# A change to a kernel

A Trainium2 kernel in raw Bass. Each change is traced through the code before it is run; then its result is given, and at the end why.

## The inputs

From the reference program:

~~~python
kernel_name = 'mk_xattn_ffn_d4_seqx_r8_6f2d93'
~~~

The reference program's inputs, by name, type and shape:

~~~text
x: float32 [1, 1024, 128]
ctx_1024: float32 [1, 6404, 128]
mask_BxSxS2_bf1: bool [1, 1024, 6404]
L0_xattn_Wq: float32 [128, 128]
L0_xattn_bq: float32 [128]
L0_xattn_Wk: float32 [128, 128]
L0_xattn_bk: float32 [128]
L0_xattn_Wv: float32 [128, 128]
L0_xattn_bv: float32 [128]
L0_xattn_Wo: float32 [128, 128]
L0_xattn_bo: float32 [128]
L0_ffn_w_gate: float32 [128, 8]
L0_ffn_c_fc: float32 [8, 128, 384]
L0_ffn_c_proj: float32 [8, 192, 128]
L1_xattn_W_q: float32 [128, 128]
L1_xattn_b_q: float32 [128]
L1_xattn_W_k: float32 [128, 128]
L1_xattn_b_k: float32 [128]
L1_xattn_W_v: float32 [128, 128]
L1_xattn_b_v: float32 [128]
L1_xattn_W_out: float32 [128, 128]
L1_xattn_b_out: float32 [128]
L1_ffn_norm_w: float32 [128]
L1_ffn_router_w: float32 [128, 8]
L1_ffn_w1: float32 [8, 128, 256]
L1_ffn_w3: float32 [8, 128, 256]
L1_ffn_w2: float32 [8, 256, 128]
L2_xattn_Wq: float32 [128, 128]
L2_xattn_Wk: float32 [128, 128]
L2_xattn_Wv: float32 [128, 128]
L2_xattn_Wo: float32 [128, 128]
L2_ffn_router_w: float32 [128, 8]
L2_ffn_router_b: float32 [8]
L2_ffn_expert_up: float32 [8, 512, 128]
L2_ffn_expert_down: float32 [8, 128, 512]
L3_xattn_W_q: float32 [128, 128]
L3_xattn_b_q: float32 [128]
L3_xattn_W_k: float32 [128, 128]
L3_xattn_b_k: float32 [128]
L3_xattn_W_v: float32 [128, 128]
L3_xattn_b_v: float32 [128]
L3_xattn_W_o: float32 [128, 128]
L3_xattn_b_o: float32 [128]
L3_ffn_Wr: float32 [8, 128]
L3_ffn_br: float32 [8]
L3_ffn_Wl1: float32 [8, 128, 512]
L3_ffn_bl1: float32 [8, 512]
L3_ffn_Wl2: float32 [8, 256, 128]
L3_ffn_bl2: float32 [8, 128]
L3_ffn_biases_N: float32 [8]
~~~

## The kernel

This version passes the check below. Parts that the changes do not touch are left out, as marked.

~~~python
from contextlib import ExitStack
import concourse.bass as bass
from concourse import mybir
ALU = mybir.AluOpType
ACT = mybir.ActivationFunctionType
AX = mybir.AxisListType
F32 = mybir.dt.float32
F16 = mybir.dt.float16
U32 = mybir.dt.uint32
U16 = mybir.dt.uint16
U8 = mybir.dt.uint8
I32 = mybir.dt.int32
P = 128
D = 128
T = 1024
NT = T // P
KEYS = 6404
HEADS, DH = 16, 8
HG = 4
NG = HEADS // HG
ROWS = P // HG
QB = 512
NQB = T // QB
QT = QB // P
KT = -(-KEYS // P)
CH = 512
NCH = -(-KEYS // CH)
VC = DH + 1
M_ROW = 3 * DH
M_SCALE = 64.0
SCALE = float(DH) ** -0.5
E = 8
EU = 4
CAPACITY = 512
MASKED = 32768.0
M_LEAST = -16384.0
FOLD = 4
PIECES = 16
CTX_PIECES = [(0, 2), (2, 6), (6, 10), (10, NCH)]
RING = 4
SIDE = 3
EARLY = 2
V_EARLY, MASK_EARLY = 5, 4
V_NORM, V_LOGITS = 6, 2
LAG = 1
FFN = [dict(fs=96, nk=2, gated=True, act=ACT.Silu, loops=1, alpha=1.0, beta=0.0),
       dict(fs=128, nk=2, gated=True, act=ACT.Silu, loops=2, alpha=1e-9, beta=1.0),
       dict(fs=128, nk=4, gated=False, act=ACT.Gelu, loops=1, alpha=1.0, beta=0.0),
       dict(fs=128, nk=2, gated=True, act=ACT.Silu, loops=1, alpha=0.0, beta=1.0)]
def keys_of(kt):
    return min(P, KEYS - kt * P)
def chunk_of(c):
    return min(CH, KEYS - c * CH)
class Count:
    def __init__(self, handle):
        self.handle, self.n = handle, 0
    def by(self, instruction, step=1):
        instruction.then_inc(self.handle, step)
        self.n += step
        return self.n
def build(nc, A, out):
    ctx = ExitStack()
    with ctx:
        def sb(name, shape, dt=F32):
            return ctx.enter_context(nc.sbuf_tensor(name, shape, dt))
        pe, act, dve, pool, sp = nc.tensor, nc.scalar, nc.vector, nc.gpsimd, nc.sync
        S = ctx.enter_context(nc.psum_tensor("scores", [P, 4, CH], F32))
        MX = ctx.enter_context(nc.psum_tensor("side", [P, SIDE, CH], F32))
        AV = ctx.enter_context(nc.psum_tensor("av", [P, CH], F32))
        MISC = MX[:, 2, :]
        ctxT = sb("ctxT", [P, KEYS])
        xs = sb("xs", [P, NT, D])
        xn = sb("xn", [P, NT, D])
        xnT = sb("xnT", [P, T])
        sq = sb("sq", [P, NT, D])
        stat = sb("stat", [P, 4, NT])
        KA = sb("KA", [P, KEYS], F16)
        KB = sb("KB", [P, KEYS], F16)
        V_all = sb("V_all", [P, KT, HEADS, VC])
        Vst = sb("Vst", [P, KT, HG, VC])
        Qst = sb("Qst", [P, NG, T], F16)
        QPa = sb("QPa", [P, HG, QB], F16)
        QPb = sb("QPb", [P, HG, QB], F16)
        prob = sb("prob", [P, RING, 2 * QB])
        kb32 = sb("kb32", [P, 2, CH])
        hi16 = sb("hi16", [P, 2, CH], F16)
        mpart = sb("mpart", [P, QT, HG, NCH])
        folds = prob[:].rearrange("p r c -> p (r c)").bitcast(F16).rearrange("p (u j c) -> p u j c", u=2, j=FOLD)
        mm = sb("mm", [P, QT, HG])
        Mx = sb("Mx", [P, QT, HG, ROWS])
        oS = sb("oS", [P, QB])
        rden = sb("rden", [P, QT, HG])
        o_tok = sb("o_tok", [P, NT, D])
        cst = sb("cst", [P, 3])
        ident = sb("ident", [P, P])
        upper = sb("upper", [P, P])
        ones = sb("ones", [P, P])
        iota = sb("iota", [P, E])
        aw = [dict(q=sb(f"Wq{i}", [P, NG, P]), k=sb(f"Wk{i}", [P, P]), v=sb(f"Wv{i}", [P, P]),
                   o=sb(f"Wo{i}", [P, P]), b=sb(f"bq{i}", [P, NG]), bk=sb(f"bk{i}", [P, 1]), r=sb(f"bvo{i}", [P, 2, P]))
# ... lines 101 to 103 left out
        kparts = nc.dram_tensor("kparts", [2, 2, P, KEYS], F16, kind="Internal").ap()
# ... lines 105 to 137 left out
        r1 = sb("r1", [P, 3, NT])
        names = ["seq", "score", "exp", "av", "mxs", "mxr", "qproj", "qsplit", "qstack", "kproj", "kcopy", "ksplit", "kput0", "kput1", "kget", "qready", "ostore",
                 "vstage", "avout", "otr", "dvs", "mtr", "proj", "evac", "stack", "h", "hact", "hready",
                 "y", "yread", "cur", "cwcur", "mload0", "mload1", "mload2", "mload3", "mconv0", "mconv1", "msum",
                 "pair", "copied", "folded"]
        handles = [ctx.enter_context(nc.semaphore("s_" + n)) for n in names]
        sem = {n: Count(h) for n, h in zip(names, handles)}
        cleared = range(min(h.num for h in handles), max(h.num for h in handles) + 1)
        assert len(cleared) == len(handles)
        d_const = Count(ctx.enter_context(nc.semaphore("d_const")))
        d_ctx = [Count(ctx.enter_context(nc.semaphore(f"d_ctx{i}"))) for i in range(len(CTX_PIECES))]
        d_stack = [Count(ctx.enter_context(nc.semaphore(f"d_stack{i}"))) for i in range(4)]
        d_attn = [Count(ctx.enter_context(nc.semaphore(f"d_attn{i}"))) for i in range(4)]
        d_ffn = [Count(ctx.enter_context(nc.semaphore(f"d_ffn{i}"))) for i in range(4)]
        d_out = Count(ctx.enter_context(nc.semaphore("d_out")))
        mask_n, mask_read = [0, 0], {}
        side = {"n": 0, "bank": 0, "read": {}}
        def side_bank(only=None):
            side["bank"] = b = side["n"] % SIDE if only is None else only
            side["n"] += 1
            wait(pe, *side["read"].get(b, ("seq", 0)))
            return MX[:, b, :]
        def side_read(name):
            side["read"][side["bank"]] = (name, sem[name].n)
        def barrier():
            nc.all_engine_barrier(sems_to_clear=cleared)
            for c in sem.values():
                c.n = 0
            mask_n[:] = [0, 0]
            mask_read.clear()
            side.update(n=0, read={})
        def wait(eng, name, value=None):
            value = sem[name].n if value is None else value
            if value > 0:
                eng.wait_ge(sem[name].handle, value)
        def after(eng):
            wait(eng, "seq")
            return eng
        def step(instruction):
            sem["seq"].by(instruction)
        def load_attn(l):
            w = aw[l % 2]
            for dst, src in ((w["q"], A[f"Wq{l}"]), (w["k"], A[f"Wk{l}"]), (w["v"], A[f"Wv{l}"]),
                             (w["o"], A[f"Wo{l}"]), (w["b"], A[f"bq{l}"]), (w["bk"], A[f"bk{l}"])):
                d_attn[l].by(sp.dma_start(dst[:], src), 16)
            d_attn[l].by(sp.dma_start(w["r"][:], A[f"bvo{l}"].partition_broadcast(P)), 16)
        def load_ffn(l):
            f = FFN[l]
            nin = f["fs"] * f["nk"] * (2 if f["gated"] else 1)
            d_ffn[l].by(sp.dma_start(Fin[:, :, 0:nin], A[f"Fin{l}"]), 16)
            d_ffn[l].by(sp.dma_start(Fout[0:f["fs"], :, 0:f["nk"], :], A[f"Fout{l}"]), 16)
# ... lines 189 to 196 left out
        def loaded(eng, c):
            eng.wait_ge(c.handle, c.n)
        for dst, src in ((xs, A["x"].rearrange("(t p) d -> p t d", p=P)), (cst, A["cst"]),
                         (ident, A["ident"]), (upper, A["upper"]), (ones, A["ones"])):
            d_const.by(sp.dma_start(dst[:], src), 16)
        d_const.by(sp.dma_start(iota[:], A["iota"].partition_broadcast(P)), 16)
        load_attn(0)
# ... lines 204 to 207 left out
        for buf in (QPa, QPb):
            pool.memset(buf[:].rearrange("p h q -> p (h q)").bitcast(F32), 0.0)
        pool.memset(V_all[:, :, :, DH:VC], 1.0)
        dve.memset(Mx[:], 0.0)
        dve.memset(KA[:].bitcast(F32), 0.0)
        barrier()
        def broadcast(ap, shape):
            return ap.broadcast_to(shape)
        def norm(dst, src, eps, centre=True, weight=None):
            full = [P, NT, D]
            cur = src
            if centre:
                step(after(dve).tensor_reduce(stat[:, 0, :], src[:], AX.X, ALU.add))
                step(after(dve).tensor_scalar(stat[:, 1, :], stat[:, 0, :], 1.0 / D, None, ALU.mult))
                step(after(dve).tensor_tensor(dst[:], src[:], broadcast(stat[:, 1, :].unsqueeze(2), full), ALU.subtract))
                cur = dst
            step(after(dve).tensor_tensor(sq[:], cur[:], cur[:], ALU.mult))
            step(after(dve).tensor_reduce(stat[:, 2, :], sq[:], AX.X, ALU.add))
            step(after(dve).tensor_scalar(stat[:, 1, :], stat[:, 2, :], 1.0 / D, eps, ALU.mult, ALU.add))
            step(after(act).activation(stat[:, 2, :], stat[:, 1, :], ACT.Sqrt))
            step(after(dve).reciprocal(stat[:, 3, :], stat[:, 2, :]))
            step(after(dve).tensor_tensor(dst[:], cur[:], broadcast(stat[:, 3, :].unsqueeze(2), full), ALU.mult))
            if weight is not None:
                step(after(dve).tensor_tensor(dst[:], dst[:], broadcast(weight[:].unsqueeze(1), full), ALU.mult))
        def transpose_tiles(dst, tile_of):
            for b in range(NQB):
                after(pe)
                for t in range(QT):
                    last = pe.transpose(S[:, b, t * P:(t + 1) * P], tile_of(b * QT + t), ident[:])
                step(last)
            step(after(act).activation(dst[:, 0:CH], S[:, 0, :], ACT.Copy))
            step(after(dve).tensor_copy(dst[:, CH:T], S[:, 1, :]))
        def stack_q(l, i):
            g, qb = i // NQB, i % NQB
            cols = slice(qb * QB, (qb + 1) * QB)
            psum = side_bank()
            sem["qproj"].by(pe.matmul(psum, aw[l % 2]["q"][:, g, :], xnT[:, cols], start=True, stop=True))
            wait(act, "qproj")
            wait(act, "qstack", i - 1)
            act.activation(hi16[:, i % 2, :], psum, ACT.Identity, bias=bq[:, 1, g:g + 1], scale=gamma)
            sem["qsplit"].by(act.activation(kb32[:, i % 2, :], psum, ACT.Identity, bias=bq[:, 0, g:g + 1], scale=beta))
            side_read("qsplit")
            wait(dve, "qsplit")
            sem["qstack"].by(dve.tensor_tensor(Qst[:, g, cols], kb32[:, i % 2, :], hi16[:, i % 2, :], ALU.add))
        def project_k(l, c, sub, only):
            w = chunk_of(c)
            cols = slice(c * CH, c * CH + w)
            slot, used = c % 2, 32 * (c // 2)
            bias = aw[l % 2]["bk"][:]
            bank = side_bank(only)[:, 0:w]
            sem["kproj"].by(pe.matmul(bank, aw[l % 2]["k"][:], ctxT[:, cols], start=True, stop=True))
            wait(act, "kproj")
            wait(act, f"kput{slot}", used)
            wait(act, "ksplit", c - 1)
            act.activation(hi16[:, slot, 0:w], bank, ACT.Identity, bias=bias)
            sem["kcopy"].by(act.activation(kb32[:, slot, 0:w], bank, ACT.Identity, bias=bias))
            side_read("kcopy")
            wait(sub, "kcopy")
            wait(sub, f"kput{slot}", used)
            sem["ksplit"].by(sub.tensor_tensor(lo16[:, slot, 0:w], kb32[:, slot, 0:w], hi16[:, slot, 0:w], ALU.subtract))
            wait(sp, "kcopy")
            wait(sp, "ksplit")
            for part, buf in enumerate((hi16, lo16)):
                sem[f"kput{slot}"].by(sp.dma_start(kparts[l % 2, part, :, cols], buf[:, slot, 0:w]), 16)
        def project_first_k():
            parts = (KB[:], prob[:].rearrange("p r c -> p (r c)").bitcast(F16)[:, 0:KEYS])
            bias = aw[0]["bk"][:]
            for d, (a, b) in zip(d_ctx, CTX_PIECES):
                loaded(pe, d)
                for c in range(a, b):
                    w = chunk_of(c)
                    cols = slice(c * CH, c * CH + w)
                    bank = side_bank()[:, 0:w]
                    sem["kproj"].by(pe.matmul(bank, aw[0]["k"][:], ctxT[:, cols], start=True, stop=True))
                    wait(act, "kproj")
                    wait(act, "ksplit", c - 1)
                    act.activation(parts[0][:, cols], bank, ACT.Identity, bias=bias)
                    sem["kcopy"].by(act.activation(kb32[:, c % 2, 0:w], bank, ACT.Identity, bias=bias))
                    side_read("kcopy")
                    wait(dve, "kcopy")
                    sem["ksplit"].by(dve.tensor_tensor(parts[1][:, cols], kb32[:, c % 2, 0:w], parts[0][:, cols],
                                                       ALU.subtract))
                wait(sp, "kcopy")
                wait(sp, "ksplit")
                cols = slice(a * CH, min(b * CH, KEYS))
                for part in range(2):
                    sem["kput0"].by(sp.dma_start(kparts[0, part, :, cols], parts[part][:, cols]), 16)
            put_k()
        def put_k():
            wait(sp, "kput0")
            wait(sp, "kput1")
        def get_stack(dst, l, g, count):
            for h in range(HG):
                for block, part in enumerate((0, 0, 1)):
                    row = ROWS * h + DH * block
                    count.by(sp.dma_start(dst[row:row + DH, :], kparts[l % 2, part, bass.ds(g * HG * DH + h * DH, DH), :]), 16)
        def mask_tile(kind, src, n, w):
            i = mask_n[kind]
            mask_n[kind] += 1
            slot = i % 2
            load, conv = f"mload{2 * kind + slot}", f"mconv{kind}"
            wait(sp, conv, i - 1)
            sem[load].by(sp.dma_start(m8[0:n, kind, slot, 0:w], src), 16)
            wait(pool, load)
            wait(pool, *mask_read.get((kind, slot), ("seq", 0)))
            sem[conv].by(pool.tensor_scalar(m16[0:n, kind, slot, 0:w], m8[0:n, kind, slot, 0:w], 1.0, MASKED,
                                            ALU.subtract, ALU.mult))
            wait(pe, conv)
            return m16[0:n, kind, slot, 0:w]
        def read_by(kind, name):
            mask_read[kind, (mask_n[kind] - 1) % 2] = (name, sem[name].n)
        ITEMS = [(qt, c, h) for qt in range(QT) for c in range(NCH) for h in range(HG)]
        def max_product(i, K, QPn, qb, masked, tile):
            qt, c, h = ITEMS[i]
            w = chunk_of(c)
            if masked and h == 0:
                first = (qb * QT + qt) * P
                tile[0] = mask_tile(1, A["mask"][first:first + P, c * CH:c * CH + w], P, w)
            bank = side_bank()[:, 0:w]
            ins = pe.matmul(bank, QPn[:, h, qt * P:(qt + 1) * P], K[:, c * CH:c * CH + w],
                            start=True, stop=not masked)
            if masked:
                ins = pe.matmul(bank, bigI[:], tile[0], start=False, stop=True)
            sem["mxs"].by(ins)
            if masked:
                read_by(1, "mxs")
            wait(dve, "mxs")
            sem["mxr"].by(dve.tensor_reduce(mpart[:, qt, h, c:c + 1], bank, AX.X, ALU.max))
            side_read("mxr")
        def phase(l, probs, ready_q, K, QP, nxt, kprep, pending, store_o, ring, qb, masked):
            softmax = l != 2
            pairs, only = (2, None) if softmax and nxt is not None else (3, SIDE - 1)
            first_score = sem["exp"].n
            items = []
            if nxt is not None and softmax:
                items = ITEMS
            mtile = [None]
            done = 0
            group_done = {}
            def max_item(i):
                if i == 0:
                    wait(pe, "qready", nxt[3])
                    wait(pe, "kget", nxt[2])
                max_product(i, nxt[0], nxt[1], 1 - qb, masked, mtile)
            mask16 = {}
            def scores(kt, half):
                n = keys_of(kt)
                if masked and half == 0:
                    mask16["tile"] = mask_tile(0, A["maskT"][kt * P:kt * P + n, qb * QB:(qb + 1) * QB], n, QB)
                r = ring["n"]
                ring["n"] += 1
                wait(pe, "exp", r - pairs + 1 if r >= first_score + pairs else first_score)
                if pairs == 3 and r % pairs == 2:
                    for b in range(2):
                        wait(pe, *side["read"].pop(b, ("seq", 0)))
                pair = S[:, 2 * (r % pairs):2 * (r % pairs) + 2, :] if r % pairs < 2 else MX[:, 0:2, :]
                if kt == 0 and half == 0:
                    wait(pe, "qready", ready_q)
                for i in range(2):
                    bank = pair[0:n, i, :]
                    ins = pe.matmul(bank, K[:, kt * P:kt * P + n], QP[:, 2 * half + i, :], start=True, stop=not masked)
                    if masked:
                        ins = pe.matmul(bank, bigI[0:n, 0:n], mask16["tile"], start=False, stop=True)
                sem["score"].by(ins)
                if masked:
                    read_by(0, "score")
                wait(act, "score")
                wait(act, "av", ring["owner"][r % RING])
                sem["exp"].by(act.activation(
                    probs[0:n, r % RING, :], pair[0:n].rearrange("p a b -> p (a b)"),
                    ACT.Exp if softmax else ACT.Sigmoid, scale=SCALE))
                group_done[2 * kt + half] = (sem["exp"].n, r)
            def attend(kt):
                n = keys_of(kt)
                wait(pe, "exp", group_done[2 * kt + 1][0])
                if kt == 0:
                    wait(pe, "avout")
                    wait(pe, "vstage")
                for h in range(HG):
                    slot = group_done[2 * kt + h // 2][1] % RING
                    ins = pe.matmul(AV[ROWS * h:ROWS * h + VC, :], Vst[0:n, kt, h, :],
                                    probs[0:n, slot, (h % 2) * QB:(h % 2) * QB + QB],
                                    start=kt == 0, stop=kt == KT - 1)
                sem["av"].by(ins)
                for half in range(2):
                    ring["owner"][group_done[2 * kt + half][1] % RING] = sem["av"].n
            def maxima(upto):
                nonlocal done
                while done < len(items) and done * (KT - EARLY) * 4 < len(items) * upto:
                    max_item(done)
                    done += 1
            for kt in range(KT + LAG):
                if kt < KT:
                    scores(kt, 0)
                    maxima(4 * kt + 2)
                    scores(kt, 1)
                    maxima(4 * kt + 3)
                    if kt == LAG - 1:
                        for p in pending:
                            p()
                        pending.clear()
                if kt >= LAG:
                    attend(kt - LAG)
                if kt < KT:
                    maxima(4 * kt + 4)
                if kprep and kt >= 3 and (kt - 3) % 3 == 0 and (kt - 3) // 3 < NCH:
                    project_k(l + 1, (kt - 3) // 3, pool, only)
                if kt == KT - EARLY and items:
                    finish_max(nxt[1], masked)
            def output():
                wait(act, "av", av_end)
                wait(act, "otr")
                sem["avout"].by(act.activation(oS[:], AV[:], ACT.Copy))
                wait(pe, "avout")
                bank = side_bank(only)
                for qt in range(QT):
                    ins = pe.transpose(bank[:, qt * P:(qt + 1) * P], oS[:, qt * P:(qt + 1) * P], ident[:])
                sem["otr"].by(ins)
                wait(dve, "otr")
                o = bank.rearrange("p (q h c) -> p q h c", q=QT, h=HG)
                dst = store_o()
                if softmax:
                    wait(dve, "ostore")
                    if masked:
                        sem["dvs"].by(dve.tensor_scalar(rden[:], o[:, :, :, DH], 1e-30, None, ALU.max))
                        wait(dve, "dvs")
                        sem["dvs"].by(dve.reciprocal(rden[:], rden[:]))
                    else:
                        sem["dvs"].by(dve.reciprocal(rden[:], o[:, :, :, DH]))
                    wait(dve, "dvs")
                    sem["ostore"].by(dve.tensor_tensor(dst, o[:, :, :, 0:DH],
                                                         broadcast(rden[:].unsqueeze(3), [P, QT, HG, DH]), ALU.mult))
                else:
                    sem["ostore"].by(dve.tensor_copy(dst, o[:, :, :, 0:DH]))
                side_read("ostore")
            av_end = sem["av"].n
            pending.append(output)
        def finish_max(QPn, masked):
            wait(dve, "mxr")
            sem["dvs"].by(dve.tensor_reduce(mm[:], mpart[:], AX.X, ALU.max))
            wait(dve, "dvs")
            wait(dve, "mtr")
            if masked:
                sem["dvs"].by(dve.tensor_scalar(mm[:], mm[:], M_LEAST * M_SCALE, None, ALU.max))
                wait(dve, "dvs")
            sem["dvs"].by(dve.tensor_scalar(Mx[:, :, :, M_ROW], mm[:], -1.0 / M_SCALE, None, ALU.mult))
            wait(pe, "dvs")
            bank = side_bank()
            for qt in range(QT):
                ins = pe.transpose(bank[:, qt * P:(qt + 1) * P], Mx[:, qt, :, :].rearrange("p h r -> p (h r)"), ident[:])
            sem["mtr"].by(ins)
            wait(dve, "mtr")
            wait(dve, "mxs")
            for h in range(HG):
                rows = slice(ROWS * h, ROWS * h + ROWS)
                sem["qready"].by(dve.tensor_tensor(QPn[rows, h, :], QPn[rows, h, :], bank[rows, :], ALU.add))
            side_read("qready")
        def fill(QPn, g, qb):
            flat = Qst[:].rearrange("p g t -> p (g t)")
            for h in range(HG):
                rows = slice(ROWS * h, ROWS * h + ROWS)
                sem["qready"].by(dve.tensor_copy(QPn[rows, h, :], flat[rows, bass.ds(g * T + qb * QB, QB)]))
        def stage_v(g):
            src = V_all[:].rearrange("p k h c -> p k (h c)")
            dst = Vst[:].rearrange("p k h c -> p k (h c)")
            w = HG * VC
            full = KT - 1
            pool.tensor_copy(dst[:, 0:full, :], src[:, 0:full, bass.ds(g * w, w)])
            n = keys_of(full)
            sem["vstage"].by(pool.tensor_copy(dst[0:n, full, :], src[0:n, full, bass.ds(g * w, w)]))
        def group(l, g, last, masked=False):
            ring = {"n": 0, "owner": [0] * RING}
            pending = []
            stage_v(g)
            if last and l < 3:
                for eng in (pe, act):
                    loaded(eng, d_attn[l + 1])
            if not last:
                get_stack(KB, l, g + 1, sem["kget"])
            fill(QPb, g, 1)
            q1 = sem["qready"].n
            def store(qb):
                def at():
                    return o_tok[:, qb * QT:(qb + 1) * QT, bass.ds(g * ROWS, ROWS)].rearrange("p q (h c) -> p q h c", h=HG)
                return at
            phase(l, prob, 0, KA, QPa, (KA, QPb, 0, q1), last and l < 3, pending, store(0), ring, 0, masked)
            ready = sem["qready"].n
            nxt = None
            if not last:
                wait(dve, "score")
                fill(QPa, g + 1, 0)
                nxt = (KB, QPa, sem["kget"].n, sem["qready"].n)
            phase(l, prob, ready, KA, QPb, nxt, False, pending, store(1), ring, 1, masked)
            for p in pending:
                p()
            if not last:
                wait(dve, "score")
                wait(dve, "kget")
                step(dve.tensor_copy(KA[:], KB[:]))
            elif l < 3:
                put_k()
            barrier()
        VJ = -(-KT // 4)
        def project_v(l, j, only=None):
            bank = side_bank(only)
            tiles = range(4 * j, min(4 * j + 4, KT))
            for kt in tiles:
                n = keys_of(kt)
                ins = pe.matmul(bank[0:n, (kt % 4) * P:(kt % 4 + 1) * P], ctxT[:, kt * P:kt * P + n],
                                aw[l % 2]["v"][:], start=True, stop=True)
            sem["proj"].by(ins)
            wait(act, "proj")
            for part in ([t for t in tiles if keys_of(t) == P], [t for t in tiles if keys_of(t) < P]):
                if part:
                    a, k, n = part[0], len(part), keys_of(part[0])
                    src = bank[0:n, (a % 4) * P:(a % 4 + k) * P].rearrange("p (k h c) -> p k h c", k=k, h=HEADS)
                    sem["evac"].by(act.activation(V_all[0:n, a:a + k, :, 0:DH], src, ACT.Copy))
            side_read("evac")
        def first_max(masked):
            tile = [None]
            wait(pe, "qready")
            for i in range(len(ITEMS)):
                max_product(i, KA, QPa, 0, masked, tile)
            finish_max(QPa, masked)
        def open_layer(l, extra):
            wait(pe, "qready")
            steps = []
            def fold(step_, *operands):
                wait(dve, "folded")
                sem["folded"].by(step_(*operands))
            def folds_of(u, qt, h, copied):
                buf = folds[:, u % 2]
                def halves(x, width):
                    return lambda: fold(dve.tensor_tensor, x[:, 0:width], x[:, 0:width], x[:, width:2 * width], ALU.max)
                flat = buf.rearrange("p j c -> p (j c)")
                w = FOLD * CH
                def first():
                    wait(dve, "copied", copied)
                    halves(flat, w)()
                todo = [first]
                while w > CH // 2:
                    w //= 2
                    todo.append(halves(flat, w))
                todo.append(lambda: fold(dve.tensor_reduce, mpart[:, qt, h, 0:2 * FOLD],
                                         flat[:, 0:w].rearrange("p (a b) -> p a b", a=2 * FOLD), AX.X, ALU.max))
                return todo
            folded = []
            for u, (qt, h) in enumerate((qt, h) for qt in range(QT) for h in range(HG)):
                if l == 0 and V_EARLY <= u + V_EARLY < VJ:
                    project_v(l, u + V_EARLY)
                if 0 < u < NG * NQB:
                    stack_q(l, u)
                for x in extra[u]:
                    x()
                for j in range(FOLD):
# ... lines 563 to 565 left out
                    for i in range(2):
                        c = 2 * j + i
                        ins = pe.matmul(pair[:, i, :], QPa[:, h, qt * P:(qt + 1) * P], KA[:, c * CH:(c + 1) * CH],
                                        start=True, stop=True)
                    sem["pair"].by(ins)
                    wait(act, "pair")
                    if u >= 2 and j == 0:
                        wait(act, "folded", folded[u - 2])
                    sem["copied"].by(act.activation(folds[:, u % 2, j, :], pair.rearrange("p a b -> p (a b)"), ACT.Copy,
                                                    scale=1.0 / M_SCALE))
                    if steps:
                        steps.pop(0)()
                    max_product((qt * NCH + 2 * FOLD + j) * HG + h, KA, QPa, 0, False, None)
                for c in range(3 * FOLD, NCH):
# ... lines 580 to 582 left out
                if u:
                    folded.append(sem["folded"].n)
                steps = folds_of(u, qt, h, sem["copied"].n)
            for x in steps:
# ... lines 587 to 591 left out
        def groups(l, masked):
            with nc.Fori(0, NG - 1) as g:
                group(l, g, False, masked)
            group(l, NG - 1, True, masked)
        MASK_N = KEYS * T // P // 2 // PIECES
        assert MASK_N * 2 * PIECES * P == KEYS * T and 257 * MASK_N < 1 << 24
        def sum_mask(i):
            flat = A["mask"].rearrange("(p r) k -> p (r k)", p=P)
            both = Vst[:].rearrange("p k h c -> p (k h c)").bitcast(U16)
            first = (i % 2) * (MASK_N + MASK_N % 2)
            buf = both[:, first:first + MASK_N]
            wait(sp, "msum", i - 1)
            sem[f"mload{i % 2}"].by(sp.dma_start(buf.bitcast(U8), flat[:, 2 * i * MASK_N:2 * (i + 1) * MASK_N]), 16)
            wait(act, f"mload{i % 2}")
            sem["msum"].by(act.activation(buf, buf, ACT.Copy, accum_out=msum[:, i:i + 1]))
        def count_mask():
            wait(dve, "msum")
            sem["dvs"].by(dve.tensor_reduce(mflag[:, 0:1], msum[:], AX.X, ALU.min))
            wait(dve, "dvs")
            sem["dvs"].by(dve.tensor_scalar(mflag[:, 1:2], mflag[:, 0:1], 257.0 * MASK_N, None, ALU.is_ge))
            wait(pe, "dvs")
            bank = side_bank()
            sem["msum"].by(pe.matmul(bank[:, 0:1], ones[:], mflag[:, 1:2], start=True, stop=True))
            wait(dve, "msum")
            sem["ostore"].by(dve.tensor_copy(mcount[:], bank[:, 0:1]))
            side_read("ostore")
        def masked_groups():
            step(after(dve).tensor_scalar(bigI[:], ident[:], MASKED, None, ALU.mult))
            fill(QPa, 0, 0)
            for t in range(NT):
# ... lines 622 to 624 left out
                wait(dve, "mload0")
                sem["msum"].by(dve.tensor_reduce(rowany[:, t:t + 1], u8, AX.X, ALU.max))
            barrier()
            first_max(True)
            barrier()
            groups(0, True)
            for kt in range(KT):
                n = keys_of(kt)
                last = pe.matmul(MISC[:, 0:HEADS * VC], ones[0:n, :], V_all[0:n, kt, :, :].rearrange("p h c -> p (h c)"),
                                 start=kt == 0, stop=kt == KT - 1)
            step(last)
            mean = MISC[:, 0:HEADS * VC].rearrange("p (h c) -> p h c", h=HEADS)[:, :, 0:DH]
            step(after(dve).tensor_scalar(vmean[:].rearrange("p (h c) -> p h c", h=HEADS), mean, 1.0 / KEYS, None, ALU.mult))
# ... lines 638 to 642 left out
        def attention(l):
            w = aw[l % 2]
            norm(xn, xs, 1e-5)
            transpose_tiles(xnT, lambda t: xn[:, t, :])
            for eng in (pe, act, dve, pool):
                loaded(eng, d_attn[l])
            for j, factor in enumerate((beta, gamma)):
# ... lines 650 to 662 left out
            if l == 0:
                for j in range(V_EARLY):
                    project_v(0, j)
                for i in range(MASK_EARLY):
                    sum_mask(i)
            for eng in (pe, dve):
                loaded(eng, d_stack[l])
            for t in range(QT):
                last = pe.matmul(AV[:, t * P:(t + 1) * P], zeros[:], zeros[:], start=True, stop=True)
            sem["proj"].by(last)
            wait(dve, "qstack")
            fill(QPa, 0, 0)
            if l != 2:
                open_layer(l, [[lambda i=i: sum_mask(i)] if l == 0 and i >= MASK_EARLY else [] for i in range(PIECES)])
            else:
                for i in range(1, NG * NQB):
                    stack_q(l, i)
# ... lines 680 to 682 left out
            if l == 0:
# ... lines 684 to 686 left out
                with nc.Else():
                    masked_groups()
            else:
                groups(l, False)
            if l != 2:
                step(after(dve).tensor_tensor(o_tok[:], o_tok[:], broadcast(w["r"][:, 0, :].unsqueeze(1), [P, NT, D]), ALU.add))
            transpose_tiles(xnT, lambda t: o_tok[:, t, :])
            for b in range(NQB):
                after(pe)
                for t in range(QT):
                    tt = b * QT + t
                    last = pe.matmul(MX[:, b, t * P:(t + 1) * P], xnT[:, tt * P:(tt + 1) * P], w["o"][:],
                                     start=True, stop=True)
                step(last)
            for b in range(NQB):
                src = MX[:, b, :].rearrange("p (t d) -> p t d", d=D)
                part = xs[:, b * QT:(b + 1) * QT, :]
                step(after(dve).tensor_tensor(part, part, src, ALU.add))
            step(after(dve).tensor_tensor(xs[:], xs[:], broadcast(w["r"][:, 1, :].unsqueeze(1), [P, NT, D]), ALU.add))
            barrier()
        def route(l, beside):
            f = FFN[l]
            full = [P, NT, E]
            L = MISC[:, 0:NT * E].rearrange("p (t e) -> p t e", e=E)
            after(pe)
            for t in range(NT):
                last = pe.matmul(L[:, t, :], xnT[:, t * P:(t + 1) * P], Wg[:], start=True, stop=True)
            step(last)
            logits = sem["seq"].n
            for x in beside[:V_LOGITS]:
                x()
            wait(dve, "seq", logits)
            if l >= 2:
                step(after(dve).tensor_tensor(lg[:], L, broadcast(rbias[:, 0, :].unsqueeze(1), full), ALU.add))
            else:
                step(after(dve).tensor_copy(lg[:], L))
            by = lg
            if l == 3:
                step(after(dve).tensor_tensor(sel[:], lg[:], broadcast(rbias[:, 1, :].unsqueeze(1), full), ALU.add))
                by = sel
            after(dve)
            for t in range(NT):
                last = dve.max(top[:, t, :], by[:, t, :])
            step(last)
            after(dve)
            for t in range(NT):
                last = dve.max_index(idx[:, t, :], top[:, t, :], by[:, t, :])
            step(last)
            step(after(dve).tensor_copy(idf[:, :, 0:2], idx[:, :, 0:2]))
            io = broadcast(iota[:].unsqueeze(1), full)
            step(after(dve).tensor_tensor(msk[:], io, broadcast(idf[:, :, 0:1], full), ALU.is_equal))
            step(after(dve).tensor_tensor(t1[:], io, broadcast(idf[:, :, 1:2], full), ALU.is_equal))
            step(after(dve).tensor_tensor(msk[:], msk[:], t1[:], ALU.add))
            step(after(dve).tensor_reduce(r1[:, 0, :], lg[:], AX.X, ALU.max))
            step(after(dve).tensor_tensor(t1[:], lg[:], broadcast(r1[:, 0, :].unsqueeze(2), full), ALU.subtract))
            step(after(act).activation(t2[:], t1[:], ACT.Exp))
            for x in beside[V_LOGITS:]:
# ... lines 744 to 750 left out
            if l == 0:
# ... lines 752 to 759 left out
                step(after(dve).tensor_tensor(t1[:], t1[:], t2[:], ALU.mult))
            step(after(dve).tensor_tensor(cw[:], t1[:], broadcast(r1[:, 1, :].unsqueeze(2), full), ALU.mult))
        def experts(l, four):
            f = FFN[l]
            fs, nk, gated = f["fs"], f["nk"], f["gated"]
            nin = fs * nk * (2 if gated else 1)
            flat = Fin[:].rearrange("p e c -> p (e c)")
            w_read = {}
            def stage(k):
                wait(pool, "h", w_read.get(k - 2, 0))
                name, eng = ("cur", pool) if k else ("cwcur", dve)
                sem[name].by(eng.tensor_copy(FinCur[:, k % 2, 0:nin], flat[:, bass.ds((four * EU + k) * 512, nin)]))
                return name, sem[name].n
            staged = {0: stage(0), 1: stage(1)}
            sem["cwcur"].by(dve.tensor_copy(cwCur[:], cw[:, :, bass.ds(four * EU, EU)]))
            if l == 3:
                b1f = b1[:].rearrange("p e c -> p (e c)")
                sem["cwcur"].by(dve.tensor_copy(b1Cur[:].rearrange("p a b -> p (a b)"),
                                                b1f[:, bass.ds(four * EU * 4, EU * 4)]))
            wait(act, "cwcur")
            wait(dve, "cwcur")
# ... lines 781 to 783 left out
            def finish(unit, k, b, hbuf, ready):
# ... lines 785 to 787 left out
                for t in range(QT):
                    for j in range(nk):
                        ins = pe.matmul(bank[:, t * P:(t + 1) * P], hT[0:fs, hbuf, j, t * P:(t + 1) * P],
                                        outf[0:fs, bass.ds(four * EU * 4 * D + (k * 4 + j) * D, D)],
                                        start=j == 0, stop=j == nk - 1)
                sem["y"].by(ins)
                wait(dve, "y")
                for t in range(QT):
# ... lines 796 to 800 left out
            for k in range(EU):
                wait(pe, *staged[k])
                for b in range(NQB):
                    hb = unit % 2
                    tok = slice(b * CH, (b + 1) * CH)
                    for j in range(nk):
                        sides = ([j, nk + j] if gated else [j])
                        q = n_act % 2
                        wait(pe, "hready", n_act - 1)
                        for s, col in enumerate(sides):
                            ins = pe.matmul(S[0:fs, 2 * q + s, :], FinCur[:, k % 2, col * fs:(col + 1) * fs], xnT[:, tok],
                                            start=True, stop=True)
                        sem["h"].by(ins)
                        wait(act, "h")
                        wait(act, "y", unit - 1)
                        bias = b1Cur[:, k, j:j + 1] if l == 3 else 0.0
                        if gated:
                            wait(act, "hready", n_act - 1)
                            sem["hact"].by(act.activation(gA[0:fs, q, :], S[0:fs, 2 * q, :], f["act"], bias=bias))
                            wait(dve, "hact")
                            if l == 3:
                                ins = dve.scalar_tensor_tensor(hT[0:fs, hb, j, :], S[0:fs, 2 * q + 1, :],
                                                               b1Cur[:, k, nk + j:nk + j + 1], gA[0:fs, q, :],
                                                               ALU.add, ALU.mult)
                            else:
                                ins = dve.tensor_tensor(hT[0:fs, hb, j, :], S[0:fs, 2 * q + 1, :], gA[0:fs, q, :],
                                                        ALU.mult)
                        else:
                            ins = act.activation(hT[0:fs, hb, j, :], S[0:fs, 2 * q, :], f["act"])
                        sem["hready"].by(ins)
                        n_act += 1
                    if todo:
                        todo.pop(0)()
                    ready = sem["hready"].n
                    def later(unit=unit, k=k, b=b, hb=hb, ready=ready):
                        finish(unit, k, b, hb, ready)
                    todo.append(later)
                    unit += 1
                w_read[k] = sem["h"].n
# ... lines 840 to 844 left out
        def ffn(l):
            f = FFN[l]
            if l < 3:
                get_stack(KA, l + 1, 0, d_stack[l + 1])
            for eng in (pe, dve, act, pool):
                loaded(eng, d_ffn[l])
            state = xs
            v_turns = [lambda j=j: project_v(l + 1, j, j % 2) for j in range(VJ if l < 3 else 0)]
            for x in v_turns[:V_NORM]:
                x()
# ... lines 855 to 858 left out
            for loop in range(f["loops"]):
                if l == 1:
                    norm(xn, zs, 1e-6, centre=False, weight=normw)
                transpose_tiles(xnT, lambda t: xn[:, t, :])
                route(l, v_turns[V_NORM:] if loop == 0 else [])
                if l == 3:
                    for b in range(NQB):
                        after(pe)
                        for t in range(QT):
                            last = pe.transpose(S[0:E, b, t * P:(t + 1) * P], cw[:, b * QT + t, :], ident[:])
                        step(last)
                        step(after(dve).tensor_copy(cwT[:, b * CH:(b + 1) * CH], S[0:E, b, :]))
                    for b in range(NQB):
                        after(pe)
                        for t in range(QT):
                            tt = b * QT + t
                            last = pe.matmul(S[:, b, t * P:(t + 1) * P], cwT[:, tt * P:(tt + 1) * P], b2[:],
                                             start=True, stop=True)
                        step(last)
                        step(after(dve).tensor_copy(yacc[:, b * QT:(b + 1) * QT, :],
                                                    S[:, b, :].rearrange("p (t d) -> p t d", d=D)))
                else:
                    step(after(dve).memset(yacc[:], 0.0))
                barrier()
# ... lines 883 to 887 left out
        zeros = sb("zeros", [P, P])
        pool.memset(zeros[:], 0.0)
        for eng in (pe, act, dve, pool):
            loaded(eng, d_const)
        barrier()
# ... lines 893 to 901 left out
def _layout(i):
# ... lines 903 to 911 left out
    def stack(w):
        s = np.zeros((D, NG, HG, 4, DH), f)
        s[:, :, :, 0:3, :] = w.reshape(D, NG, HG, 1, DH)
        return s.reshape(D, NG, P)
    for l, (pre, ns) in enumerate(names):
        wq, bq, wk, bk, wv, bv, wo, bo = (np.zeros(D, f) if n == "-" else np.asarray(i[pre + n]) for n in ns.split())
        a[f"Wq{l}"], a[f"Wk{l}"] = stack(wq.T), wk.T
        a[f"Wv{l}"], a[f"Wo{l}"] = wv.T, wo.T
# ... lines 920 to 948 left out
def kernel(**inputs):
# ... lines 950 to 954 left out
    for name, a in _layout(inputs).items():
        arrays[f"in_{name}"] = a
        args[name] = nc.dram_tensor(f"in_{name}", a.shape, _mybir.dt.from_np(a.dtype), kind="ExternalInput").ap()
    out = nc.dram_tensor("out_x", (T, D), _mybir.dt.from_np(arrays["in_x"].dtype), kind="ExternalOutput").ap()
# ... lines 959 to 962 left out
~~~

## The check

Each version is built for the chip and then run in the instruction-level simulator with its race detector on. The run must end, and the outputs must be finite and agree with the reference within bounds. A version can fail by a data race, a semaphore race, a deadlock, NaN or inf, wrong values, a read of memory that it has not written, or a refusal by the build. The simulator fills memory that was never written with NaN and refuses most reads of bytes that still belong to an earlier tile.

## Change 1, to the kernel above

~~~diff
--- before.py
+++ after.py
@@ -40,8 +40,9 @@
 RING = 4
 SIDE = 3
 EARLY = 2
-V_EARLY, MASK_EARLY = 5, 4
+V_EARLY, MASK_EARLY = 10, 2
 V_NORM, V_LOGITS = 6, 2
+V_FIRST = 8
 LAG = 1
 FFN = [dict(fs=96, nk=2, gated=True, act=ACT.Silu, loops=1, alpha=1.0, beta=0.0),
        dict(fs=128, nk=2, gated=True, act=ACT.Silu, loops=2, alpha=1e-9, beta=1.0),
@@ -337,7 +338,8 @@
         def phase(l, probs, ready_q, K, QP, nxt, kprep, pending, store_o, ring, qb, masked):
             softmax = l != 2
             pairs, only = (2, None) if softmax and nxt is not None else (3, SIDE - 1)
-            first_score = sem["exp"].n
+            drained = sem["exp"].n if ring["pairs"] != pairs else 0
+            ring["pairs"], ring["only"] = pairs, only
             items = []
             if nxt is not None and softmax:
                 items = ITEMS
@@ -356,7 +358,7 @@
                     mask16["tile"] = mask_tile(0, A["maskT"][kt * P:kt * P + n, qb * QB:(qb + 1) * QB], n, QB)
                 r = ring["n"]
                 ring["n"] += 1
-                wait(pe, "exp", r - pairs + 1 if r >= first_score + pairs else first_score)
+                wait(pe, "exp", max(r - pairs + 1, drained))
                 if pairs == 3 and r % pairs == 2:
                     for b in range(2):
                         wait(pe, *side["read"].pop(b, ("seq", 0)))
@@ -382,7 +384,7 @@
                 wait(pe, "exp", group_done[2 * kt + 1][0])
                 if kt == 0:
                     wait(pe, "avout")
-                    wait(pe, "vstage")
+                wait(pe, "vstage", 1 if kt < V_FIRST else 2)
                 for h in range(HG):
                     slot = group_done[2 * kt + h // 2][1] % RING
                     ins = pe.matmul(AV[ROWS * h:ROWS * h + VC, :], Vst[0:n, kt, h, :],
@@ -402,10 +404,8 @@
                     maxima(4 * kt + 2)
                     scores(kt, 1)
                     maxima(4 * kt + 3)
-                    if kt == LAG - 1:
-                        for p in pending:
-                            p()
-                        pending.clear()
+                    if kt in (LAG - 1, LAG) and pending:
+                        pending.pop(0)()
                 if kt >= LAG:
                     attend(kt - LAG)
                 if kt < KT:
@@ -414,12 +414,13 @@
                     project_k(l + 1, (kt - 3) // 3, pool, only)
                 if kt == KT - EARLY and items:
                     finish_max(nxt[1], masked)
-            def output():
+            def drain_av():
                 wait(act, "av", av_end)
                 wait(act, "otr")
                 sem["avout"].by(act.activation(oS[:], AV[:], ACT.Copy))
+            def output():
                 wait(pe, "avout")
-                bank = side_bank(only)
+                bank = side_bank(ring["only"])
                 for qt in range(QT):
                     ins = pe.transpose(bank[:, qt * P:(qt + 1) * P], oS[:, qt * P:(qt + 1) * P], ident[:])
                 sem["otr"].by(ins)
@@ -441,7 +442,7 @@
                     sem["ostore"].by(dve.tensor_copy(dst, o[:, :, :, 0:DH]))
                 side_read("ostore")
             av_end = sem["av"].n
-            pending.append(output)
+            pending.extend([drain_av, output])
         def finish_max(QPn, masked):
             wait(dve, "mxr")
             sem["dvs"].by(dve.tensor_reduce(mm[:], mpart[:], AX.X, ALU.max))
@@ -472,11 +473,14 @@
             dst = Vst[:].rearrange("p k h c -> p k (h c)")
             w = HG * VC
             full = KT - 1
-            pool.tensor_copy(dst[:, 0:full, :], src[:, 0:full, bass.ds(g * w, w)])
+            for a, b in ((0, V_FIRST), (V_FIRST, full)):
+                ins = pool.tensor_copy(dst[:, a:b, :], src[:, a:b, bass.ds(g * w, w)])
+                if a == 0:
+                    sem["vstage"].by(ins)
             n = keys_of(full)
             sem["vstage"].by(pool.tensor_copy(dst[0:n, full, :], src[0:n, full, bass.ds(g * w, w)]))
         def group(l, g, last, masked=False):
-            ring = {"n": 0, "owner": [0] * RING}
+            ring = {"n": 0, "owner": [0] * RING, "pairs": 2}
             pending = []
             stage_v(g)
             if last and l < 3:
@@ -498,13 +502,13 @@
                 fill(QPa, g + 1, 0)
                 nxt = (KB, QPa, sem["kget"].n, sem["qready"].n)
             phase(l, prob, ready, KA, QPb, nxt, False, pending, store(1), ring, 1, masked)
-            for p in pending:
-                p()
             if not last:
                 wait(dve, "score")
                 wait(dve, "kget")
                 step(dve.tensor_copy(KA[:], KB[:]))
-            elif l < 3:
+            for p in pending:
+                p()
+            if last and l < 3:
                 put_k()
             barrier()
         VJ = -(-KT // 4)
~~~

### Trace

1. The hunks in order.
 - Constants: V_EARLY 5→10, MASK_EARLY 4→2, new V_FIRST=8.
 - `phase` head: `first_score` becomes `drained`; `ring["pairs"]` and `ring["only"]` are written.
 - `scores`: the PE wait on exp becomes `max(r - pairs + 1, drained)`.
 - `attend`: the vstage wait is made for every kt, with value 1 or 2.
 - Pending: one entry is popped at kt 0 and one at kt 1.
 - `output` is split into `drain_av` and `output`; the bank comes from `ring["only"]`.
 - `stage_v`: three pool copies, two vstage increments.
 - `group`: ring gains "pairs": 2; the KA copy from KB moves before the last pending entries.

2. V_EARLY=10. KT = ceil(6404/128) = 51, with a last tile of 4 keys. VJ = 13. `attention(0)` projects j=0..9. In `open_layer`, `V_EARLY <= u + V_EARLY < VJ` gives u=0,1,2, so j=10,11,12. All 13 are covered. Before, 5+u for u=0..7 also covered them. In-loop calls use `side_bank(None)`, whose reader wait covers reuse. The ctxT pieces are awaited on PE in `project_first_k` by `loaded(pe, d)`; its place in `attention` is in left-out lines. If it stood after the V loop, j=0..4 would already have needed key columns up to 2560, which lie in pieces 0 and 1 (chunks up to 6); j=9 reaches column 5120, chunk 9, piece 2. Does the call come first? The lines around `for j in range(V_EARLY)` are left out above it, while the `if l == 0` block is printed whole and holds no K projection, so that call is above or in 680 to 682. K must be stacked before `loaded(eng, d_stack[l])`, which is printed right after the block, and d_stack is filled from kparts written by `project_first_k`. So the K projection stands above, and all context pieces have been awaited.

3. MASK_EARLY=2. `sum_mask` runs i=0,1 early, then `extra[u]` for u=2..15. PIECES is 16 and QT*HG = 16 units, so every piece runs in order. The load of piece i waits for msum ≥ i-1, the reader of the same slot. Its buffer is Vst, unused before `stage_v` behind the barrier. Does act's own order with other ACT work matter? msum increments come from ACT in order. Closed.

4. Phase kinds. With softmax and not last: phase 0 has nxt, pairs=2; phase 1 has nxt, pairs=2. Last group: phase 0 pairs=2, phase 1 nxt None, pairs=3. Layer 2: both phases pairs=3, only=2.
 drained: the ring starts with pairs 2. Non-last, phase 0: equal, drained=0; r=0 waits max(-1,0)=0, skipped by `value > 0`. r=2 waits exp≥1, the reader of pair 0. Phase 1 starts r=102: waits 101, the exp of r=100 with the same pair 0. Correct, since exp counts one per r from zero after a barrier.

5. Is exp.n equal to r throughout? In `group` ring["n"]=0 and sem exp is 0 after the barrier; only `scores` increments exp. Yes. Inside the Fori the trace is one body ending in a barrier that clears.

6. Switch 2→3 (last group, phase 1): drained=102. r=102: 102%3=0, pair 0; waits max(100,102)=102, all earlier exps. r=103: pair 1, waits 102. r=104: pair 2 = MX[:,0:2], also waits `side["read"].pop(0/1)`. r=105: waits 103, the exp of r=102. Fine. Layer 2, phase 0: ring pairs 2≠3, drained=exp.n=0; r=0..2 free; r=2 waits side readers. Phase 1: equal, drained=0; r=102 waits 100, that is exps 0..99; pair 102%3=0 was last used by r=99, whose exp is count 100. Good.

7. PSUM banks and deferred outputs. `drain_av` is popped at kt=0 and `output` at kt=1 of the next phase. `output` takes `ring["only"]`, the running phase's value. Last group, phase 1: only=2, so the phase-0 output uses MX bank 2, outside pair 2. Before, the closure used phase 0's None, placed ahead of r=104. Now at kt=1 after scores(1,0) is r=104, bank 2 is required and used. `side_bank(2)` waits on `side["read"][2]`. The dict entries are popped only for banks 0,1. Good. Non-last: only None, S-only scores, no overlap. Pending at group end: phase 1's own entries; ring["only"]=2 or None. With None in non-last, the banks rotate under reader waits.

8. Pending order. Phase 1 at kt=0: LAG-1=0 pops `drain_av`; then kt=1: `output` popped; then `attend(0)` at kt=1 is after it. `wait(pe, "avout")` in attend uses current n = 1, already traced. AV is overwritten by attend(0) only after drain_av. Phase 0: pending is empty, guarded. kt=1 (LAG): `output` is traced before attend(0), so PE transposes oS after avout≥1. `drain_av` waits av≥51 on ACT at kt=0, after exp 102,103 (two scores). PE issued the av matmuls of phase 0 before these. No cycle.

9. `drain_av` waits `otr` with the current n to protect oS from earlier transposes. At the group end: otr n=1 from the phase-0 output. Good. `output` in dve: `wait(dve, "ostore")` protects rden. With `store_o` closures per phase, columns are right.
 ring["owner"] for prob slots: at kt=1 of a phase r=104 uses slot 0, owner from phase-0 attends; set by `group_done`. Unchanged.

10. vstage. Count 1 after tiles 0..7, count 2 after the copy of 8..49 and the 4-row tile 50. The middle copy carries no increment. The final copy does. Is the middle copy complete when the last one finishes? The Trainium skill states that GpSimd cores do not barrier between instructions, but an instruction's completion needs all eight cores, and each core starts N+1 only when finished with its share of N. The final copy covers n=4 partitions, all in core 0; idle cores still send a dummy request, which each reaches after its share of N. The earlier form had the same full copy followed by the 4-row increment, so the shape is not new.

11. Does the PE wait on vstage value 1 meet a semaphore race? Both increments come from pool in order, and 1 is met by the first only. PE in phase 1, kt=0 waits 1 again with the value at 2; ≥ holds. Pool's WAR on Vst is behind the barrier.

12. Does sem "vstage" n=2 agree with value 2 in every group? `stage_v` is called once per group, cleared at the barrier. Yes. The `project_v` writes of V_all precede by barriers.

13. KA copy moved up: `wait(dve, "score")` covers all PE score matmuls reading KA in both phases; the maxima of phase 1 read nxt[0]=KB, and those of phase 0 read KA. Are phase-0 maxima matmuls covered? PE completes in order before later scores. `wait(dve,"kget")` covers KB. KA's copy then precedes the pending `output` dve work. `step` increments seq to 1. Does that disturb `side["read"].get(b, ("seq", 0))`? Those wait 0, so no. Does any wait in pending use seq? `drain_av` waits av and otr; `output` uses avout, the bank's reader in `side["read"]`, otr, ostore, dvs. None, the default `("seq", 0)` apart.
 KB read by the phase-1 maxima and KA copy reading KB are both reads. Next get_stack into KB comes after the barrier.

14. First-phase maxima, items 208 over 49 tiles: at kt=1 `output` takes one rotating side bank between items; `side_bank` then sets side["bank"], and `side_read("ostore")` follows at once inside `output`. In the old form this happened at kt=0. `ready` for phase 1 is taken after phase 0. `finish_max` at kt=49 is unaffected. mtr wait also intact.

15. Phase 1 with kprep False, phase 0 of a last group: kprep True with only=None, pending empty. Layer 2 last group: kprep True, phase 0, only=2, drains later at bank 2 with reader wait kcopy recorded by name. `put_k` only follows the outputs now; SP waits only.

16. Cross-engine cycle at kt=1: PE `output` waits avout (ACT) which waits av 51; ACT order: exp r=102,103, drain, exp r=104,105. PE score r=104 waits exp 102 or 103, before the drain. r=105 waits exp 104 in pairs=2, the exp of r=103. Then PE waits avout. ACT's exp of r=104 waits score and owner av ≤51. No cycle.

17. Weighing. No fault survives. The riskiest access is the AV overwrite by attend(0) of phase 1 against the deferred drain, closed by `wait(pe, "avout")` traced after `drain_av`; next is score pair reuse without the drain, closed by `r - pairs + 1`. Left-out lines in `open_layer` and `attention` remain the residual risk. The forecast is a pass.

Verdict before the run: it passes the check (chance of passing: 83 in 100).

### Result

The version passed the check.

## Why change 1 passed

A near version produced NaN or inf:

~~~text
NonfiniteError: dt.float32@side_set:[[1536, 128], [1, 1024]]_acted has 2288 nonfinite elements, 1.74560546875%
~~~

From that version to this one:

~~~diff
--- before.py
+++ after.py
@@ -340,5 +340,5 @@
             pairs, only = (2, None) if softmax and nxt is not None else (3, SIDE - 1)
             drained = sem["exp"].n if ring["pairs"] != pairs else 0
-            ring["pairs"] = pairs
+            ring["pairs"], ring["only"] = pairs, only
             items = []
             if nxt is not None and softmax:
@@ -421,5 +421,5 @@
             def output():
                 wait(pe, "avout")
-                bank = side_bank(only)
+                bank = side_bank(ring["only"])
                 for qt in range(QT):
                     ins = pe.transpose(bank[:, qt * P:(qt + 1) * P], oS[:, qt * P:(qt + 1) * P], ident[:])
~~~

The risk is the deferred `output` of phase 0 in the last group. It is now popped at kt 1 of phase 1, where `pairs` is 3 and `pair` for r=104 (104 % 3 = 2) is `MX[:, 0:2, :]`. Phase 0 itself had `only` = None. The near version kept that closure value, so `side_bank(only)` rotated. In layers 0 and 1, phase 0 takes 208 maxima banks, 1 in `finish_max` and 13 in `project_k`, 222 in all, and 222 % 3 = 0: bank 0, half of that pair.

The pop follows both `scores` calls, and PE then waits only for `avout` and the bank's recorded side reader, already popped. It does not wait for the Exp of r=104. On ACT that Exp comes after `drain_av`, so the transposes can replace scores with attention sums that Exp then overflows. The message names the side tensor with row 1536 = `SIDE` × `CH`, 128 partitions and 1024 columns, the Exp operand's shape. It names no pair of instructions, so the exact interleaving is likely, not shown.

`side_bank(ring["only"])` takes the running phase's value, 2, a bank outside the third pair. The deciding rule comes from the code: while three pairs run, side work that follows the third pair's scores and does not wait for their Exp must stay in bank `SIDE - 1`. In the passing kernel the closure's None was safe because `output` ran at kt 0, before r=104, which waits for the readers in `side["read"]`.

On a chip. No chip run of this version is shown, and a pass in the simulator leaves that open.

The trace in hindsight. The forecast was right. Step 7 decided it: it puts `output` after r=104, says "bank 2 is required and used", and explains why None was safe before. Its line "Non-last: only=None, S-only scores, no overlap" is false for layer 2, where `softmax` is false and every group runs three pairs with `only` = 2; bank 2 lies outside the third pair, so no harm follows. Steps 6, 8 and 16 close pair reuse, the AV overwrite and the cycle; their recounted values hold. Step 14 is false where it places the bank in "First-phase maxima" with "at kt=1 `output` takes one rotating side bank between items": in phase 0 `pending` is empty, as step 8 says, and only phase 1 of a group that is not last interleaves `output` with maxima. Step 17 ranks AV first, while the near version failed at the bank step 7 closed. Step 2 rested partly on left-out lines of `attention`; the pass settles its doubt about the context loads for the simulator, as it does the split `vstage` in step 10.

To carry over. When a deferred closure is moved later into a phase that assigns PSUM banks differently, check that it picks its bank from the phase in which it runs, and count the rotating index to see which bank a stale value would give.
